# A change to a kernel

A Trainium2 kernel in raw Bass. Each change is traced through the code before it is run; then its result is given, and at the end why.

## The inputs

From the reference program:

~~~python
kernel_name = 'mk_hybrid_d2_jaxref_r4_2a8d07'
~~~

The reference program's inputs, by name, type and shape:

~~~text
L0_attn_a_x: float32 [2, 2048, 256]
L0_attn_a_W_in: float32 [256, 512]
L0_attn_a_W_xproj: float32 [256, 128]
L0_attn_a_W_dt: float32 [64, 256]
L0_attn_a_b_dt: float32 [256]
L0_attn_a_W_out: float32 [256, 256]
L0_attn_a_b_out: float32 [256]
L0_attn_a_W_res: float32 [256, 32]
L0_attn_a_A_log: float32 [16]
L0_attn_b_attn_W: float32 [256, 512]
L0_attn_b_attn_b: float32 [512]
L0_attn_b_freq_W: float32 [512, 64]
L0_attn_b_freq_b: float32 [64]
L0_attn_b_out_W: float32 [128, 256]
L0_attn_b_out_b: float32 [256]
L0_attn_b_proj_W: float32 [256, 256]
L0_attn_b_proj_b: float32 [256]
L0_attn_b_identity: float32 [256]
L0_ffn_slot_init: float32 [64, 256]
L0_ffn_w1: float32 [512, 128]
L0_ffn_b1: float32 [128]
L0_ffn_w2: float32 [128, 64]
L0_ffn_b2: float32 [64]
L0_ffn_tau: float32 [1]
L0_ffn_Wih: float32 [768, 256]
L0_ffn_Whh: float32 [768, 256]
L0_ffn_bih: float32 [768]
L0_ffn_bhh: float32 [768]
L0_ffn_wq: float32 [256, 64]
L0_ffn_bq: float32 [64]
L0_ffn_wk: float32 [256, 64]
L0_ffn_bk: float32 [64]
L0_ffn_wv: float32 [256, 256]
L0_ffn_bv: float32 [256]
L0_ffn_ln_g: float32 [256]
L0_ffn_ln_b: float32 [256]
L0_ffn_wvp: float32 [256, 256]
L0_ffn_bvp: float32 [256]
L0_ffn_wo: float32 [256, 256]
L0_ffn_bo: float32 [256]
L1_attn_a_W_in: float32 [1024, 256]
L1_attn_a_conv_w: float32 [512, 4]
L1_attn_a_conv_b: float32 [512]
L1_attn_a_k_ssm: float32 [512, 1024]
L1_attn_a_D_skip: float32 [512]
L1_attn_a_W_out: float32 [256, 512]
L1_attn_b_Wq: float32 [256, 256]
L1_attn_b_Wk: float32 [256, 256]
L1_attn_b_Wv: float32 [256, 256]
L1_attn_b_Wo: float32 [256, 256]
L1_ffn_W1: float32 [1024, 256]
L1_ffn_b1: float32 [1024]
L1_ffn_W2: float32 [256, 1024]
L1_ffn_b2: float32 [256]
~~~

## The kernel

This version passes the check below. Parts that the changes do not touch are left out, as marked.

~~~python
import numpy as np
from contextlib import ExitStack
import concourse.bass as bass
from concourse import mybir
F32 = mybir.dt.float32
I32 = mybir.dt.int32
ACT = mybir.ActivationFunctionType
ALU = mybir.AluOpType
AX = mybir.AxisListType
P = 128
B, T, D = 2, 2048, 256
NT = B * T // P
TB = T // P
# ... lines 14 to 27 left out
    def sb(self, name, shape, dt=F32):
        return self.stack.enter_context(self.nc.sbuf_tensor(f"{self.name}_{name}", shape, dt))
    def ps(self, name, shape):
        return self.stack.enter_context(self.nc.psum_tensor(f"{self.name}_{name}", shape, F32))
    def sem(self, name):
        self.sems.append(self.nc.alloc_semaphore(f"{self.name}_{name}"))
        return self.sems[-1]
# ... lines 35 to 59 left out
def layernorm_phase(nc, env, name, natural=None):
    G, U = 4, 8
    x, xnT = env["x"], env["xnT"]
    with Phase(nc, name) as ph:
# ... lines 64 to 81 left out
        with nc.Block() as block:
            @block.vector
            def _(dve):
# ... lines 85 to 91 left out
                with dve.Fori(0, turns) as i:
                    for s in range(2):
# ... lines 94 to 97 left out
                        if natural is not None:
                            dve.wait_ge(natural_done, i * 2 + s + 1)
                        for g in range(G):
                            nc.vector.tensor_scalar(xn[:, s, g, :], x[:, bass.ds((i * 2 + s) * G + g, 1), :],
                                                    mvs[:, s, g, 0:1], mvs[:, s, g, 1:2],
                                                    ALU.subtract, ALU.mult).then_inc(xn_done, 1)
            @block.scalar
            def _(act):
# ... lines 106 to 108 left out
                nc.scalar.activation(lnv[:, :], mv[:, :, 1], ACT.Ln, bias=env["ln_eps"][:, 0:1]).then_inc(ln_done, 1)
                act.wait_ge(ln_done, 1)
                nc.scalar.activation(rstd[:, :], lnv[:, :], ACT.Exp, scale=-0.5).then_inc(rstd_done, 1)
# ... lines 112 to 131 left out
            if natural is not None:
# ... lines 133 to 136 left out
                        for s in range(2):
                            pool.wait_ge(xn_done, (i * 2 + s) * G + G)
                            nc.gpsimd.tensor_copy(natural[:, bass.ds((i * 2 + s) * G, G), :], xn[:, s, :, :]).then_inc(natural_done, 1)
# ... lines 140 to 147 stand in the diff
H_START = 0.01
def scan_inputs_phase(nc, env):
    ins, xnT, table, gate = env["ins"], env["xnT"], env["table"], env["gate"]
    TURNS = TB
    DH = P
    TU = T // 4
    with Phase(nc, "prep") as ph:
        w_in = ph.sb("w_in", [P, KD, 2 * D])
        w_xp = ph.sb("w_xp", [P, KD, R + 4 * N])
        w_res = ph.sb("w_res", [P, KD, 2 * N])
        w_rep = ph.sb("w_rep", [P, KD, 6, N, E])
        w_dt = ph.sb("w_dt", [R, D])
        b_dt = ph.sb("b_dt", [1, D])
        zero = ph.sb("zero", [PAD, 2 * D])
# ... lines 162 to 164 left out
        rT = ph.sb("rT", [R, B, P])
# ... lines 166 to 170 left out
        dts = ph.sb("dts", [P, B, E, 2, J])
# ... lines 172 to 188 left out
        scratch = env["scratch"]
        with nc.Block() as block:
# ... lines 191 to 222 left out
            def _(pe):
# ... lines 224 to 226 left out
                with pe.Fori(0, TURNS) as i:
# ... lines 228 to 246 left out
                    for b in range(B):
                        for q in range(6):
                            dst = (p_t0[b * N * E:(b + 1) * N * E, q, :] if q < 4 else p_t1[b * N * E:(b + 1) * N * E, q - 4, :])
# ... lines 250 to 260 left out
            def _(act):
# ... lines 262 to 264 left out
                with act.Fori(0, TURNS // 2) as pair:
                    for s in range(2):
# ... lines 267 to 287 left out
                        nc.scalar.activation(big[:, :], e[:, :], ACT.Ln, bias=env["ones"][:, 0:1]).then_inc(log_done, 1)
                for u in range(T // TU):
                    act.wait_ge(unit_done, 4 * u + 4)
                    nc.scalar.activation(xrs[:, :], xsq[:, :], ACT.Ln, scale=2.0 ** 40).then_inc(root_done, 1)
                    act.wait_ge(root_done, 2 * u + 1)
                    nc.scalar.activation(xrs[:, :], xrs[:, :], ACT.Exp, scale=-0.5, bias=env["unit_bias"][:, 0:1]).then_inc(root_done, 1)
            @block.vector
            def _(dve):
                dve.sem_inc(dts_done, 2)
                with dve.Fori(0, TURNS // 2) as pair:
                    for s in range(2):
# ... lines 299 to 316 left out
                        nc.vector.scalar_tensor_tensor(
                            dts[:, :, :, 0, :].rearrange("p b e j -> p (b e) j"), p_dt[:, :].rearrange("p (f j) -> p f j", j=J), 0.0,
                            big[:, :].rearrange("p (f j) -> p f j", j=J), ALU.max, ALU.add).then_inc(poly_done, 1)
                        dve.wait_ge(poly_done, i * 8 + 8)
                        dve.wait_ge(silu_done, (i + 1) * 3 + 1)
                        nc.vector.tensor_tensor(
                            dts[:, :, :, 1, :].rearrange("p b e j -> p (b e) j"), dts[:, :, :, 0, :].rearrange("p b e j -> p (b e) j"),
                            xin[:, s, :, :].rearrange("p b (e j) -> p (b e) j", j=J), ALU.mult).then_inc(dts_done, 1)
                dve.wait_ge(tab_copied, 2 * TURNS + 2)
                for u in range(T // TU):
                    xr = [table[:, u * TU:(u + 1) * TU, 2 + c] for c in range(2)]
                    if u:
                        dve.wait_ge(soft_done, 2 * u)
                    nc.vector.tensor_scalar(xr0[:, :], xr[0], EPS_PHASE, None, ALU.add).then_inc(unit_done, 1)
                    nc.vector.tensor_tensor(xsq[:, :], xr[1], xr[1], ALU.mult).then_inc(unit_done, 1)
                    dve.wait_ge(unit_done, 4 * u + 2)
                    nc.vector.tensor_tensor(xrs[:, :], xr0[:, :], xr0[:, :], ALU.mult).then_inc(unit_done, 1)
                    dve.wait_ge(unit_done, 4 * u + 3)
                    nc.vector.tensor_tensor(xsq[:, :], xsq[:, :], xrs[:, :], ALU.add).then_inc(unit_done, 1)
# ... lines 336 to 384 stand in the diff
            engine.sem_inc(counts[1][who], FINAL[who] - (len(order) - order.index(first)))
# ... lines 386 to 391 stand in the diff
                sp.dma_start(y_mask[:, :], ins["c_y_mask"]).then_inc(const, 16)
                sp.dma_start(mean_mat[:, :], ins["c_mean"]).then_inc(const, 16)
                sp.dma_start(h_start[:, :], ins["c_h_start"]).then_inc(const, 16)
                a_src = ins["L0_attn_a_A_log"].unsqueeze(1).to_broadcast([N, E])
                for b in range(B):
                    sp.dma_start(a_log[b * N * E:(b + 1) * N * E, :], a_src).then_inc(const, 16)
# ... lines 398 to 498 stand in the diff
                pe.wait_ge(start, 3)
                def carrier(par, slot):
                    for q in range(4):
                        rows = slice(32 * q, 32 * q + 32)
                        last = nc.tensor.matmul(p_car[slot][rows, 0:2], mean_mat[rows, :], hs[rows, :], start=False, stop=True)
                    last.then_inc(counts[par]["pe"], 1)
                def epsilon(slot, start=True):
# ... lines 506 to 523 stand in the diff
                            epsilon(1 - slot)
# ... lines 525 to 531 stand in the diff
                epsilon(0, start=False)
            @block.scalar
            def _(act):
                nc.scalar.preload_act_table_set(EXP_LN)
                act.wait_ge(const, 16 * 5)
                act.wait_ge(start, 3)
                nc.scalar.activation(a_pos[:, :], a_log[:, :], ACT.Exp).then_inc(a_ready, 1)
# ... lines 539 to 697 stand in the diff
        w_out = ph.sb("w_out", [P, KD, D])
        b_out = ph.sb("b_out", [1, D])
        yt = ph.sb("yt", [P, 2, KD, P])
        p_o = [ph.ps(f"p_o{s}", [P, 512]) for s in range(2)]
        loaded, yt_done, o_done, added = ph.sem("loaded"), ph.sem("yt_done"), ph.sem("o_done"), ph.sem("added")
        with nc.Block() as block:
# ... lines 704 to 708 left out
            def _(act):
                with act.Fori(0, NT // 2) as i:
                    for s in range(2):
                        act.wait_ge(o_done, i * 2 + s + 1)
                        nc.scalar.activation(yt[:, s, :, :], gated[:, :, bass.ds((i * 2 + s) * P, P)], ACT.Copy).then_inc(yt_done, 1)
# ... lines 714 to 732 left out
def recurrence_layer(nc, env):
    layernorm_phase(nc, env, "ln_a")
    with Phase(nc, "rec") as ph:
        env["table"] = ph.sb("table", [P, T + PAD, 6])
        env["gate"] = ph.sb("gate", [P, 2, B, T])
# ... lines 738 to 740 left out
SLOTS, TOPK = 64, 8
DQ, DH = D // 4, D // 2
# ... lines 743 to 746 left out
        self.sem, self.names = sem, names.split()
    def after(self, engine, name):
        engine.wait_ge(self.sem, self.names.index(name) + 1)
# ... lines 750 to 760 left out
def route_phase(nc, env, name):
    ins, xnT, xn, alphaT = env["ins"], env["xnT"], env["xn"], env["alphaT"]
    G = 4
    with Phase(nc, name) as ph:
        w1 = ph.sb("w1", [P, 2 * KD, DH])
# ... lines 766 to 782 left out
        inv = ph.sb("inv", [P, 2, G])
        alpha = ph.sb("alpha", [P, 2, G, SLOTS])
# ... lines 785 to 796 left out
        taken = ph.sem("taken")
        chain = Chain(first, "abs_tau tau mean mean_copied bias bias1")
        turns_a, turns_b = NT // G // 2, TB // G // 2
        with nc.Block() as block:
# ... lines 801 to 821 left out
            def _(pe):
# ... lines 823 to 834 left out
                with pe.Fori(0, turns_a) as i:
# ... lines 836 to 842 left out
                    for s in range(2):
# ... lines 844 to 846 left out
                        for g in range(G):
                            dst = p_l[s][:, g * SLOTS:(g + 1) * SLOTS]
# ... lines 849 to 937 left out
def slot_phase(nc, env, name):
    ins, slots, sums, values = env["ins"], env["slots"], env["slot_sums"], env["slot_values"]
    W = {"wihT": ("c_WihT", 3 * D), "whhT": ("c_WhhT", 3 * D), "wq": ("L0_ffn_wq", DQ), "wk": ("L0_ffn_wk", DQ),
         "wv": ("L0_ffn_wv", D), "wvp": ("L0_ffn_wvp", D), "wo": ("L0_ffn_wo", D)}
    with Phase(nc, name) as ph:
# ... lines 943 to 948 left out
        denom, inv = ph.sb("denom", [P, 1]), ph.sb("inv", [P, 1])
        si, siT, sT = ph.sb("si", [P, D]), ph.sb("siT", [P, KD, P]), ph.sb("sT", [P, KD, P])
        rz, t1, t2, n_, s_new, snT = (ph.sb("rz", [P, 2 * D]), ph.sb("t1", [P, D]), ph.sb("t2", [P, D]), ph.sb("n", [P, D]),
# ... lines 952 to 961 left out
        DMAS = len(W) + 8 + KD
        with nc.Block() as block:
# ... lines 964 to 1022 left out
                def op(name, out, in_, func, **kw):
                    chain.before(act, name)
                    nc.scalar.activation(out, in_, func, **kw).then_inc(done, 1)
# ... lines 1026 to 1044 left out
            def _(dve):
                dve.wait_ge(loaded, 16 * DMAS)
                def op(name, build):
                    chain.before(dve, name)
                    build().then_inc(done, 1)
                def tt(name, out, a, b, alu):
                    op(name, lambda: nc.vector.tensor_tensor(out, a, b, alu))
# ... lines 1052 to 1129 left out
GT = 512
NG = B * T // GT
# ... lines 1132 to 1135 left out
def mix_start_phase(nc, env):
    ins, xnT, parts, mix, mix_bias = env["ins"], env["xnT"], env["parts"], env["mix"], env["mix_bias"]
    with Phase(nc, "mix0") as ph:
# ... lines 1139 to 1153 left out
        taken = ph.sem("taken")
        chain = Chain(first, "wide freq wT_p wT prod prod_copied lead bias_p bias_copied")
        DMAS = 4 + 3 * KD + 2 * KD + 2
# ... lines 1157 to 1234 left out
def mix_levels_phase(nc, env):
    ins, parts, mix, mix_bias, q_out = env["ins"], env["parts"], env["mix"], env["mix_bias"], env["q_out"]
    GP = GT // P
    W = D + 2 * NF
    with Phase(nc, "mix") as ph:
        sel = ph.sb("sel", [P, 2, P])
        g = ph.sb("g", [P, 2, GT])
        turns, off, red, arg, sc = (ph.sb(n, [P, 2, GT]) for n in ("turns", "off", "red", "arg", "sc"))
        zb = ph.sb("zb", [P, 2, GP, W])
        big, inv = ph.sb("big", [P, 2, GP]), ph.sb("inv", [P, 2, GP])
# ... lines 1245 to 1248 left out
        loaded, taken = ph.sem("loaded"), ph.sem("taken")
# ... lines 1250 to 1253 left out
        with nc.Block() as block:
# ... lines 1255 to 1259 left out
            def _(pe):
                def freqs(level, j, m):
                    slot, b = j % 2, j // (NG // B)
# ... lines 1263 to 1271 left out
                def products(j, m):
# ... lines 1273 to 1294 left out
            def _(act):
                def bias(j, m):
# ... lines 1297 to 1458 left out
def ternary_phase(nc, env, name):
    ins, x, xnT = env["ins"], env["x"], env["xnT"]
    GP = GT // P
    with Phase(nc, name) as ph:
# ... lines 1463 to 1466 left out
        sums, scale, minus = ph.sb("sums", [P, 2]), ph.sb("scale", [P, 2]), ph.sb("minus", [P, 2])
# ... lines 1468 to 1520 left out
                def op(name, build):
                    chain.before(dve, name)
                    build().then_inc(first, 1)
                op("scale", lambda: nc.vector.tensor_scalar(scale[:, :], p_h[0][:, 0:2], 0.5 / (D * DFF), 0.5 * EPS_TERNARY, ALU.mult, ALU.add))
# ... lines 1525 to 1541 left out
CT = CH // P
TAPS = 4
KT = 1024
NB = 256
BT = NB // P
BLOCKS = T // NB
KB = KT // NB
LAGS = KB + 1
RING = LAGS
DV = 320
def long_filter_phase(nc, env):
    ins, spectra, forward = env["ins"], env["filter_spectra"], env["forward"]
    with Phase(nc, "filter") as ph:
# ... lines 1555 to 1559 left out
        with nc.Block() as block:
# ... lines 1561 to 1587 left out
            def _(dve):
                dve.wait_ge(loaded, 64)
                nc.vector.tensor_tensor(taps[0:1, 0, :], taps[0:1, 0, :], skip[:, :], ALU.add).then_inc(skip_added, 1)
                for l in range(LAGS):
                    dve.wait_ge(k_copied, 4 * min(l + 1, KB))
                    for mt in range(2):
                        for c in range(2):
                            minus = (mt + c) % 2 == 0
                            dst, shifted = spectra[:, l, mt, c, :], k_spec[:, max(l - 1, 0), mt, 1 - c, :]
# ... lines 1597 to 1602 left out
def convolution_phase(nc, env):
    ins, x, xnT = env["ins"], env["x"], env["xnT"]
    G, forward, inverse = env["filter_spectra"], env["forward"], env["inverse"]
    STEPS = range(-1, BLOCKS + 2)
    HALO = TAPS - 1
    with Phase(nc, "conv") as ph:
# ... lines 1609 to 1617 left out
        gate = ph.sb("gate", [P, CT, NB])
# ... lines 1619 to 1627 left out
        taken = ph.sem("taken")
        DMAS = 3 + CT
# ... lines 1630 to 1815 left out
HEADS, HD = 16, 16
THETA = 10000.0
PARTS = 3
HG = 4
# ... lines 1820 to 1824 left out
def attention_inputs_phase(nc, env):
    ins, xnT, v, scratch = env["ins"], env["xnT"], env["v"], env["qk_scratch"]
    GP = GT // P
# ... lines 1828 to 1833 left out
        t1, t2, rot, rest = (ph.sb(n, [P, 2, GT]) for n in ("t1", "t2", "rot", "rest"))
# ... lines 1835 to 1840 left out
        last_done, xt_done, v_done, v_copied, taken = (ph.sem(n) for n in ("last_done", "xt_done", "v_done", "v_copied", "taken"))
# ... lines 1842 to 1919 left out
def attention_phase(nc, env):
    ins, v, out, scratch = env["ins"], env["v"], env["attended"], env["qk_scratch"]
    CHUNKS = T // GT
    GP = GT // P
    UNITS = HG * TB
    STEPS = [(c, kt) for c in range(CHUNKS) for kt in range(GP * (c + 1))]
# ... lines 1926 to 1936 left out
        mask_in = ph.sb("mask_in", [P, 2, P])
# ... lines 1938 to 1945 left out
        inv = ph.sb("inv", [P, GP, HG])
# ... lines 1947 to 1953 left out
        taken = ph.sem("taken")
# ... lines 1955 to 1961 left out
                def load(s, it):
                    b, hg = it // (GROUPS // B), it % (GROUPS // B)
                    for w, dst in enumerate((qT[s], kT[s])):
                        for n, term in enumerate(TERMS):
                            src = scratch[w, bass.ds(b, 1), term[w], bass.ds(hg * (HG * HD), HG * HD), :] if not isinstance(it, int) else \
                                scratch[w, b:b + 1, term[w], hg * HG * HD:(hg + 1) * HG * HD, :]
                            sp.dma_start(dst[n * HD:(n + 1) * HD, :, :], src.rearrange("o (h d) t -> d (o h) t", d=HD)).then_inc(qk_in[s], 16)
# ... lines 1969 to 2253 left out
    token, odd, half = np.arange(NB), np.arange(2), np.arange(NB // 2)
# ... lines 2255 to 2274 left out
def program(nc, env):
    with ExitStack() as stack:
# ... lines 2277 to 2279 left out
        env["scratch"] = nc.dram_tensor("scan_scratch", (B, T + PAD, 2 * D), F32, kind="Internal").ap()
        env["qk_scratch"] = nc.dram_tensor("qk_scratch", (2, B, PARTS, D, T), BF16, kind="Internal").ap()
# ... lines 2282 to 2294 left out
~~~

## The check

Each version is built for the chip and then run in the instruction-level simulator with its race detector on. The run must end, and the outputs must be finite and agree with the reference within bounds. A version can fail by a data race, a semaphore race, a deadlock, NaN or inf, wrong values, a read of memory that it has not written, or a refusal by the build. The simulator fills memory that was never written with NaN and refuses most reads of bytes that still belong to an earlier tile.

## Change 1, to the kernel above

~~~diff
--- before.py
+++ after.py
@@ -140,8 +140,8 @@
 N, R = 16, 64
 E = 4
 J = D // E
-C8 = 8
-PAD = 2 * C8
+CS = 32
+PAD = 2 * CS
 EPS_PHASE = 1e-10
 EPS_MAG = 1e-8
 LN2 = float(np.log(2.0))
@@ -336,49 +336,48 @@
                     dve.wait_ge(root_done, 2 * u + 2)
                     nc.vector.tensor_tensor(xr[0], xr0[:, :], xrs[:, :], ALU.mult).then_inc(soft_done, 1)
                     nc.vector.tensor_tensor(xr[1], xr[1], xrs[:, :], ALU.mult).then_inc(soft_done, 1)
-DVE_STEP = ["t", "c0", "t2", "w0", "r2", "w1", "sq0", "sq1", "n2", "uw0", "uw1", "h0", "h1", "hp", "nh", "A0", "lm", "dl", "dot", "el", "al", "arg", "pk"]
-ACT_STEP = ["l", "M", "E", "ln2", "L1", "rsq", "R", "th2", "l2", "inv", "lnh", "nsq", "ru", "lnn", "rs", "cm", "k2"]
-POOL_STEP = ["c1", "bx", "bxe", "A1", "PK", "u"]
+DVE_STEP = ["c", "w", "sq", "r2", "n2", "bx0", "bx1", "uw0", "uw1", "h0", "h1", "nh", "lm", "dot", "G", "dl", "s", "V0", "V1"]
+ACT_STEP = ["al", "l", "M", "ln2", "E", "L1", "rsq", "R", "th2", "l2", "inv", "lnh", "nsq", "lnn", "rs", "eG", "cm"]
 PE_STEP = ["carrier", "y"]
-STEPS = {"dve": (DVE_STEP, "h0"), "act": (ACT_STEP, "l2"), "pool": (POOL_STEP, "A1"), "pe": (PE_STEP, "carrier")}
+STEPS = {"dve": (DVE_STEP, "h0"), "act": (ACT_STEP, "l2"), "pe": (PE_STEP, "carrier")}
 def scan_phase(nc, env):
     ins, table, gate, gated = env["ins"], env["table"], env["gate"], env["xnT"]
     scratch = env["scratch"]
-    NCH = T // C8
+    NCH = T // CS
     SHIFT = 2.0 ** 10
-    FINAL = {who: C8 * len(order) for who, (order, _) in STEPS.items()}
+    EIGHTH = float(np.log(0.125))
+    FINAL = {who: CS * len(order) for who, (order, _) in STEPS.items()}
+    CLEARS = len(STEPS)
+    LEAVERS = len(STEPS) + 1
     with Phase(nc, "scan") as ph:
-        step_in = ph.sb("step_in", [P, 2, C8, 2, J])
-        tab = ph.sb("tab", [P, 2, C8, 5])
-        tab_c = ph.sb("tab_c", [P, C8, 2])
-        c_masked = ph.sb("c_masked", [P, 2, C8, 2, 8])
+        step_in = ph.sb("step_in", [P, 2, CS, 2, J])
+        tab = ph.sb("tab", [P, 2, CS, 6])
+        c_masked = ph.sb("c_masked", [P, 2, CS, 2, 8])
         y_mask = ph.sb("y_mask", [P, 8])
         mean_mat = ph.sb("mean_mat", [P, 32])
         eps_row = ph.sb("eps_row", [1, 3])
         h_start = ph.sb("h_start", [P, 2])
         a_neg, a_log, a_pos = ph.sb("a_neg", [P, 1]), ph.sb("a_log", [P, 1]), ph.sb("a_pos", [P, 1])
-        alpha = ph.sb("alpha", [P, 2, C8, J])
-        decay = ph.sb("decay", [P, 2, C8, 2, J])
-        bx = ph.sb("bx", [P, 2, C8, 4, J])
-        hb = ph.sb("hb", [P, 2, 3, J])
-        pairs = {n: ph.sb(n, [P, 2, J]) for n in ("c", "w", "sq", "uw", "PK", "u", "pk")}
-        A = ph.sb("A", [P, 2, 2, J])
-        v = {n: ph.sb(n, [P, J]) for n in ("t", "t2", "r2", "n2", "nh", "lm", "dl", "el", "al", "arg", "k2",
-                                           "l", "M", "ln2", "E", "rsq", "L1", "R", "th2", "l2", "inv", "lnh", "ru", "cm")}
-        hs = ph.sb("hs", [P, 2])
-        squares, products = ph.sb("squares", [P, 3]), ph.sb("products", [P, 2])
-        dot, nsq, lnn, rs = (ph.sb(n, [P, 1]) for n in ("dot", "nsq", "lnn", "rs"))
+        alpha = ph.sb("alpha", [P, 2, J])
+        hb = ph.sb("hb", [P, 2, 2, J])
+        c, w, sq, uw, bx, V = (ph.sb(n, [P, 2, J]) for n in ("c", "w", "sq", "uw", "bx", "V"))
+        r2, n2, rsq, R, th2, l2, inv, lnh, nh, lm, G, dl, eG, cm = (
+            ph.sb(n, [P, J]) for n in ("r2", "n2", "rsq", "R", "th2", "l2", "inv", "lnh", "nh", "lm", "G", "dl", "eG", "cm"))
+        lr, M, E2, L1, ln2 = (ph.sb(n, [P, J]) for n in ("lr", "M", "E2", "L1", "ln2"))
+        hs, products = ph.sb("hs", [P, 2]), ph.sb("products", [P, 2])
+        squares, nsq, lnn = ph.sb("squares", [P, 3]), ph.sb("nsq", [P, 1]), ph.sb("lnn", [P, 1])
+        dot, s_, rs = (ph.sb(n, [P, 1]) for n in ("dot", "s", "rs"))
         p_car = [ph.ps(f"p_car{k}", [P, 512]) for k in range(2)]
         p_y = [ph.ps(f"p_y{k}", [P, 512]) for k in range(2)]
         const, start, a_ready, h_ready = ph.sem("const"), ph.sem("start"), ph.sem("a_ready"), ph.sem("h_ready")
         dma_in = [ph.sem(f"dma_in{k}") for k in range(2)]
-        tab_in, mask_in, alpha_in, decay_in = ph.sem("tab_in"), ph.sem("mask_in"), ph.sem("alpha_in"), ph.sem("decay_in")
+        tab_in, mask_in, bx_first, al_first = ph.sem("tab_in"), ph.sem("mask_in"), ph.sem("bx_first"), ph.sem("al_first")
         y_out, left, cleared, taken = ph.sem("y_out"), ph.sem("left"), ph.sem("cleared"), ph.sem("taken")
         counts = [{who: ph.sem(f"{who}_steps{par}") for who in STEPS} for par in range(2)]
         DMAS = B * E
         def after(engine, who, name, par, k):
             if k < 0:
-                par, k = 1 - par, C8 - 1
+                par, k = 1 - par, CS - 1
             engine.wait_ge(counts[par][who], k * len(STEPS[who][0]) + STEPS[who][0].index(name) + 1)
         def before_step_0(engine, who):
             order, first = STEPS[who]
@@ -386,6 +385,8 @@
         def leave(engine, k):
             if k == 1:
                 engine.sem_inc(left, 1)
+        def following(par, k):
+            return (par, k + 1) if k < CS - 1 else (1 - par, 0)
         with nc.Block() as block:
             @block.sync
             def _(sp):
@@ -398,101 +399,45 @@
                 def load(par, t0):
                     for b in range(B):
                         for e in range(E):
-                            src = scratch[b, bass.ds(t0, C8), e * 2 * J:(e + 1) * 2 * J].unsqueeze(0).to_broadcast([N, C8, 2 * J])
+                            src = scratch[b, bass.ds(t0, CS), e * 2 * J:(e + 1) * 2 * J].unsqueeze(0).to_broadcast([N, CS, 2 * J])
                             dst = step_in[b * N * E + e:(b + 1) * N * E:E, par, :, :, :].rearrange("p t f j -> p t (f j)")
                             sp.dma_start(dst, src).then_inc(dma_in[par], 16)
                 load(0, 0)
-                load(1, C8)
-                sp.sem_inc(cleared, len(STEPS))
+                sp.sem_inc(cleared, CLEARS)
                 with sp.Fori(0, NCH // 2) as i:
                     for par in range(2):
                         n = i * 2 + par
                         for who in STEPS:
                             sp.wait_ge(counts[1 - par][who], FINAL[who])
-                        sp.wait_ge(left, (n + 1) * len(STEPS))
+                        sp.wait_ge(left, (n + 1) * LEAVERS)
                         sp.sem_inc(taken, 1)
                         for who in STEPS:
                             sp.sem_clear(counts[1 - par][who]).then_inc(cleared, 1)
-                        sp.wait_ge(alpha_in, n + 1)
-                        load(par, (n + 2) * C8)
-                for par in range(2):
-                    sp.wait_ge(dma_in[par], (NCH // 2 + 1) * DMAS * 16)
+                        load(1 - par, (n + 1) * CS)
+                sp.wait_ge(dma_in[0], (NCH // 2 + 1) * DMAS * 16)
+                sp.wait_ge(dma_in[1], (NCH // 2) * DMAS * 16)
             @block.gpsimd
             def _(pool):
-                def tt(out, a, b, op):
-                    return nc.gpsimd.tensor_tensor(out, a, b, op)
                 for m, val in ((eps_row[:, 0:1], EPS_PHASE), (eps_row[:, 1:2], 0.0), (eps_row[:, 2:3], 1e-9)):
                     nc.gpsimd.memset(m[:, :], val).then_inc(start, 1)
                 pool.wait_ge(const, 16 * 5)
                 def tables(par, t0, n):
-                    nc.gpsimd.tensor_copy(tab[:, par, :, 0:2], table[:, bass.ds(t0, C8), 0:2]).then_inc(tab_in, 1)
-                    nc.gpsimd.tensor_copy(tab[:, par, :, 3:5], table[:, bass.ds(t0, C8), 2:4]).then_inc(tab_in, 1)
-                    nc.gpsimd.tensor_copy(tab_c[:, :, :], table[:, bass.ds(t0, C8), 4:6]).then_inc(tab_in, 1)
-                    pool.wait_ge(tab_in, n * 4 + 3)
+                    nc.gpsimd.tensor_copy(tab[:, par, :, :], table[:, bass.ds(t0, CS), :]).then_inc(tab_in, 1)
+                    pool.wait_ge(tab_in, n + 1)
                     pool.sem_inc(taken, 1)
-                    nc.gpsimd.tensor_scalar(tab[:, par, :, 2], tab[:, par, :, 0], -1.0, None, ALU.mult).then_inc(tab_in, 1)
-                    tt(c_masked[:, par, :, :, :].rearrange("p t c m -> p (t c) m"),
-                       tab_c[:, :, :].rearrange("p t c -> p (t c)").unsqueeze(2).to_broadcast([P, C8 * 2, 8]),
-                       y_mask[:, :].unsqueeze(1).to_broadcast([P, C8 * 2, 8]), ALU.mult).then_inc(mask_in, 1)
-                def b_product(par, k):
-                    return tt(bx[:, par, k, 1:4, :], step_in[:, par, k, 1, :].unsqueeze(1).to_broadcast([P, 3, J]),
-                              tab[:, par, k, 0:3].unsqueeze(2).to_broadcast([P, 3, J]), ALU.mult)
-                def b_shifted(par, k):
-                    return nc.gpsimd.tensor_scalar(bx[:, par, k, 0, :], bx[:, par, k, 1, :], EPS_PHASE, None, ALU.add)
-                def decays(par, n):
-                    pool.wait_ge(alpha_in, n + 1)
-                    pool.sem_inc(taken, 1)
-                    nc.gpsimd.tensor_scalar(decay[:, par, :, 0, :], alpha[:, par, :, :], -1.0, 1.0, ALU.mult, ALU.add).then_inc(decay_in, 1)
-                def expos(par):
-                    nc.gpsimd.tensor_scalar(decay[:, par, :, 1, :], alpha[:, par, :, :], -0.25, 1.25, ALU.mult, ALU.add).then_inc(decay_in, 1)
-                def after_state(par, k, slot, par_next, k_next):
-                    sem = counts[par]["pool"]
-                    state = hb[:, slot, 1:3, :]
-                    after(pool, "dve", "hp", par, k)
-                    tt(A[:, :, 1, :], state, bx[:, par_next, k_next, 2:4, :], ALU.mult).then_inc(sem, 1)
-                    after(pool, "dve", "A0", par, k)
-                    after(pool, "pool", "A1", par, k)
-                    tt(pairs["PK"][:, :, :], A[:, 0, :, :], A[:, 1, :, :], ALU.add).then_inc(sem, 1)
-                    after(pool, "act", "ru", par, k)
-                    tt(pairs["u"][:, :, :], state, v["ru"][:, :].unsqueeze(1).to_broadcast([P, 2, J]), ALU.mult).then_inc(sem, 1)
+                    nc.gpsimd.tensor_tensor(c_masked[:, par, :, :, :],
+                                            tab[:, par, :, 4:6].unsqueeze(3).to_broadcast([P, CS, 2, 8]),
+                                            y_mask[:, :].unsqueeze(1).unsqueeze(1).to_broadcast([P, CS, 2, 8]), ALU.mult).then_inc(mask_in, 1)
                 tables(0, 0, 0)
-                pool.wait_ge(tab_in, 4)
-                pool.wait_ge(dma_in[0], DMAS * 16)
-                for k in range(C8):
-                    b_product(0, k).then_inc(start, 1)
-                for k in range(C8):
-                    pool.wait_ge(start, 3 + C8)
-                    b_shifted(0, k).then_inc(start, 1)
-                decays(0, 0)
-                expos(0)
-                before_step_0(pool, "pool")
-                after_state(1, C8 - 1, 1, 0, 0)
                 with pool.Fori(0, NCH // 2) as i:
                     for par in range(2):
                         n = i * 2 + par
-                        sem = counts[par]["pool"]
-                        pool.wait_ge(cleared, (n + 1) * len(STEPS))
+                        pool.wait_ge(cleared, (n + 1) * CLEARS)
                         pool.sem_inc(taken, 1)
-                        for k in range(C8):
-                            slot, nxt = k % 2, 1 - par
-                            after(pool, "act", "cm", par, k - 1)
-                            after(pool, "pool", "u", par, k - 1)
-                            tt(pairs["c"][:, 1, :], pairs["u"][:, 1, :], v["cm"][:, :], ALU.mult).then_inc(sem, 1)
-                            if k == 0:
-                                after(pool, "pe", "y", par, -1)
-                                tables(nxt, (n + 1) * C8, n + 1)
-                                pool.wait_ge(dma_in[nxt], ((n + 1) // 2 + 1) * (DMAS * 16))
-                                pool.wait_ge(tab_in, n * 4 + 8)
-                                pool.sem_inc(taken, 1)
-                            b_product(nxt, k).then_inc(sem, 1)
-                            after(pool, "pool", "bx", par, k)
-                            b_shifted(nxt, k).then_inc(sem, 1)
-                            if k == 3:
-                                decays(nxt, n + 1)
-                            if k == 4:
-                                expos(nxt)
-                            after_state(par, k, slot, par if k < C8 - 1 else nxt, (k + 1) % C8)
-                            leave(pool, k)
+                        after(pool, "pe", "y", par, -1)
+                        after(pool, "dve", "V1", par, -1)
+                        pool.sem_inc(left, 1)
+                        tables(1 - par, (n + 1) * CS, n + 1)
             @block.tensor
             def _(pe):
                 pe.wait_ge(const, 16 * 5)
@@ -506,18 +451,18 @@
                     nc.tensor.matmul(p_car[slot][:, 0:3], env["ones"][0:1, :], eps_row[:, :], start=start, stop=not start)
                 epsilon(1)
                 before_step_0(pe, "pe")
-                after(pe, "dve", "h1", 1, C8 - 1)
+                after(pe, "dve", "h1", 1, CS - 1)
                 carrier(1, 1)
-                after(pe, "pe", "carrier", 1, C8 - 1)
+                after(pe, "pe", "carrier", 1, CS - 1)
                 pe.sem_inc(counts[1]["pe"], 1)
                 epsilon(0)
                 with pe.Fori(0, NCH // 2) as i:
                     for par in range(2):
                         n = i * 2 + par
-                        pe.wait_ge(cleared, (n + 1) * len(STEPS))
+                        pe.wait_ge(cleared, (n + 1) * CLEARS)
                         pe.wait_ge(mask_in, n + 1)
                         pe.sem_inc(taken, 1)
-                        for k in range(C8):
+                        for k in range(CS):
                             slot = k % 2
                             after(pe, "dve", "h1", par, k)
                             carrier(par, slot)
@@ -525,7 +470,7 @@
                             for half in range(2):
                                 for comp in range(2):
                                     last = nc.tensor.matmul(p_y[par][J * half:J * half + J, k * 4:k * 4 + 4],
-                                                            hb[:, slot, 2 * comp, :], c_masked[:, par, k, comp, 4 * half:4 * half + 4],
+                                                            hb[:, slot, comp, :], c_masked[:, par, k, comp, 4 * half:4 * half + 4],
                                                             start=(comp == 0), stop=(comp == 1))
                             last.then_inc(counts[par]["pe"], 1)
                             leave(pe, k)
@@ -539,159 +484,144 @@
                 act.wait_ge(a_ready, 1)
                 nc.scalar.activation(a_neg[:, :], a_pos[:, :], ACT.Copy, scale=-1.0).then_inc(a_ready, 1)
                 act.wait_ge(a_ready, 2)
-                def op(par, name, src, func, **kw):
-                    dst = {"lnn": lnn, "rs": rs}.get(name, v.get(name))
-                    nc.scalar.activation(dst[:, :], src[:, :], func, **kw).then_inc(counts[par]["act"], 1)
-                def alphas(par):
-                    nc.scalar.activation(alpha[:, par, :, :], step_in[:, par, :, 0, :], ACT.Exp, scale=a_neg[:, 0:1]).then_inc(alpha_in, 1)
+                def op(par, dst, src, func, **kw):
+                    nc.scalar.activation(dst, src, func, **kw).then_inc(counts[par]["act"], 1)
                 def after_state(par, k, slot):
                     after(act, "act", "th2", par, k)
-                    op(par, "l2", v["th2"], ACT.Ln, bias=EPS_MAG)
+                    op(par, l2[:, :], th2[:, :], ACT.Ln, bias=EPS_MAG)
                     after(act, "act", "l2", par, k)
-                    op(par, "inv", v["l2"], ACT.Exp, scale=-0.5)
+                    op(par, inv[:, :], l2[:, :], ACT.Exp, scale=-0.5)
                     after(act, "dve", "nh", par, k)
-                    op(par, "lnh", v["nh"], ACT.Ln)
+                    op(par, lnh[:, :], nh[:, :], ACT.Ln)
                     after(act, "pe", "carrier", par, k)
-                    nc.scalar.activation(squares[:, :], p_car[slot][:, 0:3], ACT.Square, accum_out=nsq[:, :]).then_inc(counts[par]["act"], 1)
-                    after(act, "act", "lnh", par, k)
-                    op(par, "ru", v["lnh"], ACT.Exp, scale=-0.5)
+                    op(par, squares[:, :], p_car[slot][:, 0:3], ACT.Square, accum_out=nsq[:, :])
                     after(act, "act", "nsq", par, k)
-                    op(par, "lnn", nsq, ACT.Ln)
+                    op(par, lnn[:, :], nsq[:, :], ACT.Ln)
                     after(act, "act", "lnn", par, k)
-                    op(par, "rs", lnn, ACT.Exp, scale=-0.5)
-                    after(act, "dve", "arg", par, k)
-                    op(par, "cm", v["arg"], ACT.Exp, scale=-0.5)
-                    after(act, "dve", "pk", par, k)
-                    nc.scalar.activation(v["k2"][:, :], pairs["pk"][:, 1, :], ACT.Square).then_inc(counts[par]["act"], 1)
+                    op(par, rs[:, :], lnn[:, :], ACT.Exp, scale=-0.5, bias=EIGHTH)
+                    after(act, "dve", "G", par, k)
+                    op(par, eG[:, :], G[:, :], ACT.Exp, scale=0.5)
+                    after(act, "dve", "s", par, k)
+                    op(par, cm[:, :], dl[:, :], ACT.Exp, scale=s_[:, 0:1])
                 act.wait_ge(dma_in[0], DMAS * 16)
-                alphas(0)
+                nc.scalar.activation(alpha[:, 0, :], step_in[:, 0, 0, 0, :], ACT.Exp, scale=a_neg[:, 0:1]).then_inc(al_first, 1)
                 before_step_0(act, "act")
                 act.wait_ge(h_ready, 2)
-                after_state(1, C8 - 1, 1)
+                after_state(1, CS - 1, 1)
                 with act.Fori(0, NCH // 2) as i:
                     for par in range(2):
                         n = i * 2 + par
-                        act.wait_ge(cleared, (n + 1) * len(STEPS))
+                        act.wait_ge(cleared, (n + 1) * CLEARS)
                         act.sem_inc(taken, 1)
-                        for k in range(C8):
+                        for k in range(CS):
+                            nxt, k_nxt = following(par, k)
+                            if k == CS - 1:
+                                act.wait_ge(dma_in[nxt], ((n + 1) // 2 + 1) * (DMAS * 16))
+                            op(par, alpha[:, (k + 1) % 2, :], step_in[:, nxt, k_nxt, 0, :], ACT.Exp, scale=a_neg[:, 0:1])
                             after(act, "dve", "r2", par, k)
-                            op(par, "l", v["r2"], ACT.Ln)
+                            op(par, lr[:, :], r2[:, :], ACT.Ln, bias=EPS_MAG)
                             after(act, "act", "l", par, k)
-                            op(par, "M", v["l"], ACT.Exp, scale=0.5)
+                            op(par, M[:, :], lr[:, :], ACT.Exp, scale=0.5)
+                            after(act, "dve", "n2", par, k)
+                            op(par, ln2[:, :], n2[:, :], ACT.Ln, scale=SHIFT * SHIFT, bias=SHIFT * SHIFT * (EPS_PHASE * EPS_PHASE + 1e-24))
                             after(act, "act", "M", par, k)
-                            op(par, "E", v["M"], ACT.Exp, scale=-2.0)
-                            after(act, "dve", "n2", par, k)
-                            op(par, "ln2", v["n2"], ACT.Ln, scale=SHIFT * SHIFT)
+                            op(par, E2[:, :], M[:, :], ACT.Exp, scale=-2.0)
                             after(act, "act", "E", par, k)
-                            op(par, "L1", v["E"], ACT.Ln, bias=1.0)
+                            op(par, L1[:, :], E2[:, :], ACT.Ln, bias=1.0)
                             after(act, "act", "ln2", par, k)
-                            op(par, "rsq", v["ln2"], ACT.Exp, scale=-0.5, bias=float(np.log(2.0 * SHIFT)))
+                            op(par, rsq[:, :], ln2[:, :], ACT.Exp, scale=-0.5, bias=float(np.log(2.0 * SHIFT)))
                             after(act, "act", "L1", par, k)
-                            op(par, "R", v["L1"], ACT.Exp, scale=-1.0)
+                            op(par, R[:, :], L1[:, :], ACT.Exp, scale=-1.0)
                             after(act, "act", "R", par, k)
-                            op(par, "th2", v["R"], ACT.Square, scale=2.0, bias=-1.0)
+                            op(par, th2[:, :], R[:, :], ACT.Square, scale=2.0, bias=-1.0)
                             after_state(par, k, k % 2)
                             leave(act, k)
-                            if k == 1:
-                                act.wait_ge(dma_in[1 - par], ((n + 1) // 2 + 1) * (DMAS * 16))
-                                alphas(1 - par)
             @block.vector
             def _(dve):
                 dve.wait_ge(const, 16 * 5)
                 dve.wait_ge(start, 3)
                 def tt(sem, out, a, b, op):
                     nc.vector.tensor_tensor(out, a, b, op).then_inc(sem, 1)
-                def ts(sem, out, a, s1, s2, op0, op1=None):
-                    (nc.vector.tensor_scalar(out, a, s1, s2, op0, op1) if op1 is not None else nc.vector.tensor_scalar(out, a, s1, None, op0)).then_inc(sem, 1)
                 def stt(sem, out, in0, scalar, in1, op0, op1, **kw):
                     nc.vector.scalar_tensor_tensor(out, in0, scalar, in1, op0, op1, **kw).then_inc(sem, 1)
-                def both(m):
-                    return m.unsqueeze(1).to_broadcast([P, 2, J])
-                def after_state(par, k, slot, par_next, k_next, wait_tables=None):
+                def b_products(sem, par, k):
+                    for comp in range(2):
+                        nc.vector.tensor_scalar(bx[:, comp, :], step_in[:, par, k, 1, :], tab[:, par, k, comp:comp + 1], None, ALU.mult).then_inc(sem, 1)
+                def after_state(par, k, slot):
                     sem = counts[par]["dve"]
-                    state = hb[:, slot, 1:3, :]
+                    nxt, k_nxt = following(par, k)
                     after(dve, "dve", "h0", par, k)
-                    ts(sem, hb[:, slot, 1, :], hb[:, slot, 0, :], EPS_PHASE, None, ALU.add)
                     after(dve, "act", "th2", par, k)
-                    stt(sem, v["nh"][:, :], hb[:, slot, 0, :], 2 * EPS_PHASE, v["th2"][:, :], ALU.mult, ALU.add)
-                    if wait_tables is not None:
-                        after(dve, "pool", "bx", par, 0)
-                    after(dve, "dve", "hp", par, k)
-                    tt(sem, A[:, :, 0, :], state, bx[:, par_next, k_next, 1:3, :], ALU.mult)
+                    stt(sem, nh[:, :], hb[:, slot, 0, :], 2 * EPS_PHASE, th2[:, :], ALU.mult, ALU.add)
                     after(dve, "act", "inv", par, k)
-                    stt(sem, v["lm"][:, :], v["inv"][:, :], 2 * EPS_MAG, v["l2"][:, :], ALU.mult, ALU.add)
-                    if wait_tables is not None:
-                        dve.wait_ge(decay_in, wait_tables * 2 + 2)
+                    stt(sem, lm[:, :], inv[:, :], 2 * EPS_MAG, l2[:, :], ALU.mult, ALU.add)
+                    after(dve, "pe", "carrier", par, k)
+                    stt(sem, products[:, :], p_car[slot][:, 0:2], 1.0, tab[:, nxt, k_nxt, 2:4], ALU.mult, ALU.mult, accum_out=dot[:, :])
+                    after(dve, "act", "lnh", par, k)
                     after(dve, "dve", "lm", par, k)
-                    tt(sem, v["dl"][:, :], decay[:, par_next, k_next, 0, :], v["lm"][:, :], ALU.mult)
-                    after(dve, "act", "nsq", par, k)
-                    if wait_tables is not None:
-                        dve.wait_ge(tab_in, wait_tables * 4 + 4)
-                    stt(sem, products[:, :], p_car[slot][:, 0:2], 1.0, tab[:, par_next, k_next, 3:5], ALU.mult, ALU.mult, accum_out=dot[:, :])
-                    tt(sem, v["el"][:, :], decay[:, par_next, k_next, 1, :], v["lm"][:, :], ALU.mult)
+                    tt(sem, G[:, :], lm[:, :], lnh[:, :], ALU.subtract)
+                    stt(sem, dl[:, :], alpha[:, (k + 1) % 2, :], 1.0, lm[:, :], ALU.subtract, ALU.mult)
+                    after(dve, "act", "rs", par, k)
                     after(dve, "dve", "dot", par, k)
-                    ts(sem, v["al"][:, :], v["dl"][:, :], dot[:, 0:1], None, ALU.mult)
-                    after(dve, "dve", "al", par, k)
-                    after(dve, "act", "rs", par, k)
-                    stt(sem, v["arg"][:, :], v["al"][:, :], rs[:, 0:1], v["el"][:, :], ALU.mult, ALU.subtract)
-                    after(dve, "pool", "PK", par, k)
-                    tt(sem, pairs["pk"][:, :, :], pairs["PK"][:, :, :], both(v["ru"][:, :]), ALU.mult)
+                    nc.vector.tensor_scalar(s_[:, :], rs[:, :], dot[:, 0:1], -0.125, ALU.mult, ALU.add).then_inc(sem, 1)
+                    after(dve, "act", "eG", par, k)
+                    stt(sem, V[:, 0, :], hb[:, slot, 0, :], EPS_PHASE, eG[:, :], ALU.add, ALU.mult)
+                    tt(sem, V[:, 1, :], hb[:, slot, 1, :], eG[:, :], ALU.mult)
+                def output(par, t0):
+                    nc.vector.tensor_tensor(
+                        gated[:, :, :].rearrange("p h (b t) -> p (h b) t", b=B)[:, :, bass.ds(t0, CS)],
+                        p_y[par][:, 0:4 * CS].rearrange("p (t m) -> p m t", m=4),
+                        gate[:, :, :, :].rearrange("p h b t -> p (h b) t")[:, :, bass.ds(t0, CS)], ALU.mult).then_inc(y_out, 1)
+                dve.wait_ge(dma_in[0], DMAS * 16)
+                dve.wait_ge(tab_in, 1)
+                b_products(bx_first, 0, 0)
+                dve.wait_ge(bx_first, 2)
                 before_step_0(dve, "dve")
                 sem = counts[1]["dve"]
                 nc.vector.tensor_scalar(hs[:, :], h_start[:, :], float(J), None, ALU.mult).then_inc(h_ready, 1)
                 nc.vector.tensor_copy(hb[:, 1, 0, :], h_start[:, 0:1].to_broadcast([P, J])).then_inc(sem, 1)
                 dve.wait_ge(h_ready, 1)
-                nc.vector.tensor_copy(hb[:, 1, 2, :], h_start[:, 1:2].to_broadcast([P, J])).then_inc(sem, 1)
-                nc.vector.memset(v["th2"][:, :], H_START ** 2).then_inc(h_ready, 1)
+                nc.vector.tensor_copy(hb[:, 1, 1, :], h_start[:, 1:2].to_broadcast([P, J])).then_inc(sem, 1)
+                nc.vector.memset(th2[:, :], H_START ** 2).then_inc(h_ready, 1)
                 dve.wait_ge(h_ready, 2)
-                dve.wait_ge(start, 3 + 2 * C8)
-                after_state(1, C8 - 1, 1, 0, 0, 0)
+                dve.wait_ge(al_first, 1)
+                after_state(1, CS - 1, 1)
                 with dve.Fori(0, NCH // 2) as i:
                     for par in range(2):
                         n = i * 2 + par
                         sem = counts[par]["dve"]
-                        dve.wait_ge(cleared, (n + 1) * len(STEPS))
+                        dve.wait_ge(cleared, (n + 1) * CLEARS)
                         dve.sem_inc(taken, 1)
-                        for k in range(C8):
+                        for k in range(CS):
                             slot = k % 2
+                            nxt, k_nxt = following(par, k)
                             after(dve, "act", "cm", par, k - 1)
-                            after(dve, "dve", "pk", par, k - 1)
-                            tt(sem, v["t"][:, :], v["cm"][:, :], pairs["pk"][:, 0, :], ALU.add)
-                            after(dve, "pool", "u", par, k - 1)
-                            tt(sem, pairs["c"][:, 0, :], pairs["u"][:, 0, :], v["cm"][:, :], ALU.mult)
-                            after(dve, "dve", "t", par, k)
-                            tt(sem, v["t2"][:, :], v["t"][:, :], v["t"][:, :], ALU.mult)
-                            if k == 0:
-                                dve.wait_ge(counts[1 - par]["pool"], FINAL["pool"])
-                            after(dve, "dve", "c0", par, k)
-                            tt(sem, pairs["w"][:, 0, :], pairs["c"][:, 0, :], bx[:, par, k, 0, :], ALU.add)
-                            after(dve, "dve", "t2", par, k)
-                            after(dve, "act", "k2", par, k - 1)
-                            stt(sem, v["r2"][:, :], v["t2"][:, :], EPS_MAG, v["k2"][:, :], ALU.add, ALU.add)
-                            after(dve, "pool", "c1", par, k)
-                            tt(sem, pairs["w"][:, 1, :], pairs["c"][:, 1, :], bx[:, par, k, 2, :], ALU.add)
-                            for q in range(2):
-                                after(dve, "dve", f"w{q}", par, k)
-                                tt(sem, pairs["sq"][:, q, :], pairs["w"][:, q, :], pairs["w"][:, q, :], ALU.mult)
-                            after(dve, "dve", "sq1", par, k)
-                            stt(sem, v["n2"][:, :], pairs["sq"][:, 0, :], 1e-24, pairs["sq"][:, 1, :], ALU.add, ALU.add)
+                            after(dve, "dve", "V1", par, k - 1)
+                            tt(sem, c[:, :, :], V[:, :, :], cm[:, :].unsqueeze(1).to_broadcast([P, 2, J]), ALU.mult)
+                            after(dve, "dve", "c", par, k)
+                            tt(sem, w[:, :, :], c[:, :, :], bx[:, :, :], ALU.add)
+                            after(dve, "dve", "w", par, k)
+                            tt(sem, sq[:, :, :], w[:, :, :], w[:, :, :], ALU.mult)
+                            after(dve, "dve", "sq", par, k)
+                            tt(sem, r2[:, :], sq[:, 0, :], sq[:, 1, :], ALU.add)
+                            after(dve, "dve", "r2", par, k)
+                            stt(sem, n2[:, :], w[:, 0, :], 2 * EPS_PHASE, r2[:, :], ALU.mult, ALU.add)
+                            if k == CS - 1:
+                                dve.wait_ge(dma_in[nxt], ((n + 1) // 2 + 1) * (DMAS * 16))
+                                dve.wait_ge(tab_in, n + 2)
+                                dve.sem_inc(taken, 1)
+                            b_products(sem, nxt, k_nxt)
                             after(dve, "act", "rsq", par, k)
-                            for q in range(2):
-                                tt(sem, pairs["uw"][:, q, :], pairs["w"][:, q, :], v["rsq"][:, :], ALU.mult)
-                            after(dve, "dve", "uw0", par, k)
+                            stt(sem, uw[:, 0, :], w[:, 0, :], EPS_PHASE, rsq[:, :], ALU.add, ALU.mult)
+                            tt(sem, uw[:, 1, :], w[:, 1, :], rsq[:, :], ALU.mult)
                             after(dve, "act", "R", par, k)
-                            stt(sem, hb[:, slot, 0, :], v["R"][:, :], 0.5, pairs["uw"][:, 0, :], ALU.subtract, ALU.mult, accum_out=hs[:, 0:1])
-                            after(dve, "dve", "uw1", par, k)
-                            stt(sem, hb[:, slot, 2, :], v["R"][:, :], 0.5, pairs["uw"][:, 1, :], ALU.subtract, ALU.mult, accum_out=hs[:, 1:2])
-                            last = k == C8 - 1
-                            after_state(par, k, slot, 1 - par if last else par, (k + 1) % C8, n + 1 if last else None)
-                            if last:
-                                after(dve, "pe", "y", par, k)
-                                nc.vector.tensor_tensor(
-                                    gated[:, :, :].rearrange("p h (b t) -> p (h b) t", b=B)[:, :, bass.ds(n * C8, C8)],
-                                    p_y[par][:, 0:4 * C8].rearrange("p (t m) -> p m t", m=4),
-                                    gate[:, :, :, :].rearrange("p h b t -> p (h b) t")[:, :, bass.ds(n * C8, C8)], ALU.mult).then_inc(y_out, 1)
+                            for comp in range(2):
+                                after(dve, "dve", f"uw{comp}", par, k)
+                                stt(sem, hb[:, slot, comp, :], R[:, :], 0.5, uw[:, comp, :], ALU.subtract, ALU.mult, accum_out=hs[:, comp:comp + 1])
+                            after_state(par, k, slot)
                             leave(dve, k)
+                        after(dve, "pe", "y", par, CS - 1)
+                        output(par, n * CS)
 def scan_output_phase(nc, env):
     ins, x, gated = env["ins"], env["x"], env["xnT"]
     with Phase(nc, "yout") as ph:
~~~

### Trace

1. Hunks in order.
- C8=8 becomes CS=32, and PAD goes from 16 to 64.
- The step lists become dve 19 names, act 17, pe 2, with no pool list. CLEARS=3, LEAVERS=4, NCH=64.
- Buffers: `tab` is 6 wide, `alpha` is `[P,2,J]`, `bx` is single, `hb` has two components, and `V`, `G`, `eG`, `s_` are new. `decay`, `A`, `PK`, `pk`, `u` go.
- Sync: `load` moves to one chunk ahead, into `1 - par`.
- Pool: only `tables` remains.
- PE: the indices of `hb` change.
- Act: `al`, `eG` and new biases appear, and `cm` takes `s_` as scale.
- DVE: a new step body, and `dot` now waits for `carrier` instead of `nsq`.

2. Do the name lists match the increments? DVE issues c, w, sq, r2, n2, bx0, bx1, uw0, uw1, h0, h1, nh, lm, dot, G, dl, s, V0, V1: 19, as listed. Act issues al, l, M, ln2, E, L1, rsq, R, th2, l2, inv, lnh, nsq, lnn, rs, eG, cm: 17, as listed. FINAL is 608, 544 and 64. The pre-loop part adds 10 on DVE (h0 to V1) and 8 on act (l2 to cm), which matches the indices of `first`. The counts agree.

3. Can the clears or `left` stall? `left` gets one from each of dve, act and pe at k == 1, plus one from pool: 4 per chunk, against `(n + 1) * LEAVERS`. `cleared` starts at 3 and gains 3 per chunk. Pool waits on `counts[1 - par]` only after `cleared`, and adds to `left` after both waits, so the clear is behind its waits. DVE's trailing wait on `y` of par precedes its `leave` in chunk n+1, and `counts[par]` is cleared only after that. No cycle or semaphore race appears.

4. Loads. Chunk 0 loads parity 1 at row 32, and act at k=31 waits for `dma_in[1]` at 1*128. Chunk 1 loads parity 0 at row 64, waited at 2*128. Chunk 62 loads parity 1 at 2016, its 32nd load, waited at (63//2+1)=32 times 128. Chunk 63 loads rows 2048 to 2079, inside T+PAD=2112. The final waits are 33 and 32 loads. Each load follows FINAL of the chunk that read that parity, so no reader is overwritten. How the pad of `table` is filled stands in left-out lines.

5. `tab` and `c_masked`. Pool waits for `y` and `V1` of the last step of the previous chunk, so the readers of parity `1 - par` are done. DVE waits `tab_in` at n+2 before the next b_products at k=31, and PE waits `mask_in` at n+1. The first `tab_in` is 1 before bx_first. These accesses are ordered.

6. Single buffers. `bx` is rewritten after the wait on `sq`, hence after `w` read it. The next `w` follows a wait on `V1`, past bx1. `alpha[(k+1)%2]` is read by `dl` behind act's `lnh`, which is past `al`, and it is rewritten two steps later, after `cm` waited for `s`. `hb[:, slot]` is rewritten at k+2, after DVE waited for carrier k+1, which follows y of k. `G`, `dl`, `rs` and `V` are closed by the `eG`, `s` and `cm` waits. `V1` reads h1 behind DVE's wait on `lm`.

7. Space: `step_in` grows from 8 to 32 KiB, while `decay` (8 KiB), most of `bx` (16 KiB) and most of `alpha` (4 KiB) shrink or go. `c_masked` becomes 4 KiB and `table` gains about 1.1 KiB. The net change is small. `p_y` uses 128 of 512 columns.

8. Who touches the bank of `p_car[slot]`? Act runs `after(act, "pe", "carrier", par, k)` and then `op(par, squares[:, :], p_car[slot][:, 0:3], ACT.Square, ...)`. DVE runs `after(dve, "pe", "carrier", par, k)` and then `stt(... p_car[slot][:, 0:2] ...)`. Is there another order between the two reads? Before `dot`, DVE has waited for act's `inv` (index 10), while `nsq` is index 12. Act has waited for DVE's `nh`, which comes before `dot`. `G` waits for `lnh`, but only after `dot` is issued. `rs` is waited for only before `s`. So nothing places `nsq` before `dot` or the reverse.

9. Is that a fault if both only read? The Trainium skill's page "PSUM — Partial Sum Buffer" states that a ScalarE read and a VectorE read of one bank and quadrant at once raise PSUM_COLLISION, reads against reads included, and readers then mostly get wrong data. Both operands span all 128 partitions, hence all four quadrants. The removed line `after(dve, "act", "nsq", par, k)` carried this order: `dot` used no value of `nsq`. Both engines are released by the same carrier increment, so the overlap is likely as well as possible, first in the pre-loop `after_state(1, CS - 1, 1)`.

10. PSUM reuse otherwise: `epsilon(1 - slot)` at step k follows `h1` of k, which follows DVE's wait on `cm` of k-1, past nsq and dot. That write is closed.

11. The algebra. Write a for alpha and q for nsq^-0.5 times dot. Old: `cm` and `ru` give an exponent of 0.5*(1.25-0.25a)*lm - 0.5*(1-a)*lm*q - 0.5*lnh. New: 0.5*(lm-lnh) + (a-1)*lm*(0.125*q - 0.125). The constant parts agree: 0.5*lm + 0.125*(1-a)*lm. The q terms are 0.5 against 0.125. Is a factor 4 restored elsewhere? Columns 2:4 of `table` are copied unscaled in both versions, `mean_mat` cancels between dot and rs, and no hunk touches `unit_bias`. So the phase term shrinks fourfold. Its effect on the final output against the bounds cannot be sized here.

12. Another rewritten formula: (w0+eps)^2 + w1^2 is r2 + 2*eps*w0 + eps^2, and the bias of `ln2` supplies eps^2 + 1e-24 times SHIFT^2. It agrees with the old n2.

13. Weighing: the chunk protocol, loads and buffers close. Two faults stand. The unordered act and DVE reads of one `p_car` bank occur in every step, starting before the loop, and would be reported while the run is under way. The fourfold change of the phase term would show only at the comparison. The forecast is a PSUM bank conflict between `nsq` and `dot`, with wrong values as the second candidate if read pairs are let through.

Verdict before the run: it fails with a data race (chance of passing: 12 in 100).

### Result

The version failed with a data race.

~~~text
PsumBankConflict: PSUM bank conflict (core 0): DVE READ(scan_p_car1) and the earlier Activation READ(scan_p_car1) both use PSUM bank 1, partitions 0-31, and nothing orders them: the earlier instruction is Activation instruction #209 and engine DVE is only synchronized with Activation instructions through #207.
Prior Instruction I-1886 : ACT Activation wait:S[scan_pe_steps1]>=63 out=[dt.float32@scan_squares_set:[[3, 128], [1, 3]], dt.float32@scan_nsq_set:[[1, 128], [1, 1]]] in=[dt.float32@scan_p_car1_set:[[512, 128], [1, 3]], 0, 1, 0] func=ActivationFunctionType.Square  update:S[scan_act_steps1]++1
Current Instruction I-4067 : DVE TensorScalarPtr wait:S[scan_pe_steps1]>=63 out=[dt.float32@scan_products_set:[[2, 128], [1, 2]], dt.float32@scan_dot_set:[[1, 128], [1, 1]]] in=[dt.float32@scan_p_car1_set:[[512, 128], [1, 2]], 1, dt.float32@scan_tab_set+2:[[384, 128], [1, 2]]] op0=AluOpType.mult reverse0=False op1=AluOpType.mult reverse1=False apply_transpose=False is_tensor_scalar_addr=False is_scalar_tensor_tensor=True is_tensor_tensor_scan=False negate_second_output=False  update:S[scan_dve_steps1]++1
~~~

## Trying a fix

Steps 8 and 9 found this: Activation #209 is `nsq`, the DVE instruction is `dot`; both wait for `scan_pe_steps1` 63, and DVE knows Activation through #207, `inv`. DVE needs `nsq` before `dot`. Step 11's fourfold loss is mended too: `rs` needs factor 0.5.

~~~diff
--- before.py
+++ after.py
@@ -346,5 +346,5 @@
     NCH = T // CS
     SHIFT = 2.0 ** 10
-    EIGHTH = float(np.log(0.125))
+    HALF = float(np.log(0.5))
     FINAL = {who: CS * len(order) for who, (order, _) in STEPS.items()}
     CLEARS = len(STEPS)
@@ -499,5 +499,5 @@
                     op(par, lnn[:, :], nsq[:, :], ACT.Ln)
                     after(act, "act", "lnn", par, k)
-                    op(par, rs[:, :], lnn[:, :], ACT.Exp, scale=-0.5, bias=EIGHTH)
+                    op(par, rs[:, :], lnn[:, :], ACT.Exp, scale=-0.5, bias=HALF)
                     after(act, "dve", "G", par, k)
                     op(par, eG[:, :], G[:, :], ACT.Exp, scale=0.5)
@@ -556,5 +556,5 @@
                     after(dve, "act", "inv", par, k)
                     stt(sem, lm[:, :], inv[:, :], 2 * EPS_MAG, l2[:, :], ALU.mult, ALU.add)
-                    after(dve, "pe", "carrier", par, k)
+                    after(dve, "act", "nsq", par, k)
                     stt(sem, products[:, :], p_car[slot][:, 0:2], 1.0, tab[:, nxt, k_nxt, 2:4], ALU.mult, ALU.mult, accum_out=dot[:, :])
                     after(dve, "act", "lnh", par, k)
~~~

`nsq` itself waits for `carrier`, so its count orders `dot` behind both the matmul and the Activation read. It needs only DVE's `nh`, issued earlier, so no cycle arises and no count changes. With factor 0.5, the exponents of `eG` and `cm` sum to the old one, assuming the left-out table lines are unchanged. The remaining risk is a buffer or semaphore race that the early stop hid, or rounding in the new formulas. Chance of passing: 82 in 100.

The patched version passed the check.

The pass confirms that the `nsq` wait closes the conflict, a cure; the patched version was not run on a chip. `HALF` was not tested alone, so the pass does not show that the check needed it. "It needs only DVE's `nh`" leaves out PE's `carrier`, which waits for `h1`, also issued earlier. `G` and `dl` now also stand behind `nsq`; `dot` could instead follow `dl`, with `DVE_STEP` reordered. The forecast's table assumption rests on left-out lines.

## Why change 1 failed

The Trainium skill's page "PSUM — Partial Sum Buffer" gives the rule: a ScalarE read and a VectorE read of one bank and quadrant at once collide, with mostly wrong data. Before the change, `dot` stood behind `nsq`. A run on a chip would be harmed whenever the two overlap. The second fault has its own rule: a factor folded into `rs` must keep the whole exponent, and 0.5 keeps the old q term.

The trace in hindsight. The forecast was right, by the real cause. Steps 8 and 9 decided it. Recounted: lists of 19, 17 and 2 names, FINAL 608, 544 and 64, `inv` at index 10 and `nsq` at 12.

Step 11's second fault stands by arithmetic. The patched version does not have it, but no run had the `nsq` wait with the factor 0.125, so its effect on the outputs is unknown. Step 4 left the pad of `table` open, on left-out lines; the patched version keeps those accesses, and its pass bears them out in the simulator only.

To carry over. When a change removes or swaps a wait before a PSUM access, check whether that wait also kept another engine's read or write of the same bank and quadrant apart, even if the value it waited for is not used there.
